# A change to a kernel

A Trainium2 kernel in raw Bass. Each change is traced through the code before it is run; then its result is given, and at the end why.

## The inputs

From the reference program:

~~~python
kernel_name = 'mk_adj_resnorm_d2_adj_r2_bc81e4'
_drawn_inputs = setup_inputs
def setup_inputs(seed: int=0):
    np.random.seed(seed)
    _w = jnp.asarray
    def _rec_inputs():
        import jax
        import jax.numpy as jnp
        _gk = jax.random.key(seed)
        x = -0.0005207 + 1.001 * jax.random.normal(jax.random.fold_in(_gk, 1), (8192, 128), jnp.float32)
        _a = jax.random.bernoulli(jax.random.fold_in(_gk, 2), 0.00195312, (8192, 8192))
        _a = jnp.logical_or(_a, jnp.swapaxes(_a, -1, -2))
        _a = jnp.logical_or(_a, jnp.eye(8192, dtype=bool))
        adj = _a.astype(jnp.int32)
        return (x, adj)
    x, adj = _rec_inputs()
    def _L0_gnn_setup():
        import jax, jax.numpy as jnp
        import numpy as np
        N = 4096
        D_IN = 128
        D_OUT = 128
        NEG_INF = -9000000000000000.0
        key = jax.random.key(seed)
        k1, k2, k3, k4 = jax.random.split(key, 4)
        node_features = jax.random.normal(k1, (N, D_IN), dtype=jnp.float32)
        adjacency_matrix = jax.random.randint(k2, (N, N), 0, 2, dtype=jnp.int32)
        W = jax.random.normal(k3, (D_OUT, D_IN), dtype=jnp.float32) / np.sqrt(D_IN)
        b_W = jnp.zeros((D_OUT,), dtype=jnp.float32)
        a_vec = jax.random.normal(k4, (2 * D_OUT,), dtype=jnp.float32) / np.sqrt(2 * D_OUT)
        b_a = jnp.zeros((1,), dtype=jnp.float32)
        return {'node_features': node_features, 'adjacency_matrix': adjacency_matrix, 'W': W, 'b_W': b_W, 'a_vec': a_vec, 'b_a': b_a}
    _L0_gnn_all = _L0_gnn_setup()
    _L0_gnn_in = {k: v for k, v in _L0_gnn_all.items() if k in ('W', 'b_W', 'a_vec', 'b_a')}
    del _L0_gnn_all
    def _L1_gnn_setup():
        import jax, jax.numpy as jnp
        import numpy as np
        N, IN_DIM, OUT_DIM = (4096, 128, 128)
        NEG_INF = -1000000000.0
        key = jax.random.key(seed)
        k1, k2, k3, k4 = jax.random.split(key, 4)
        X = jax.random.normal(k1, (N, IN_DIM), dtype=jnp.float32)
        A = jax.random.randint(k2, (N, N), 0, 2).astype(jnp.int32)
        W_fc = jax.random.normal(k3, (IN_DIM, OUT_DIM), dtype=jnp.float32) * (1.0 / np.sqrt(IN_DIM))
        b_fc = jnp.zeros((OUT_DIM,), dtype=jnp.float32)
        w_att = jax.random.normal(k4, (2 * OUT_DIM,), dtype=jnp.float32) * (1.0 / np.sqrt(2 * OUT_DIM))
        b_att = jnp.zeros((), dtype=jnp.float32)
        return {'X': X, 'A': A, 'W_fc': W_fc, 'b_fc': b_fc, 'w_att': w_att, 'b_att': b_att}
    _L1_gnn_all = _L1_gnn_setup()
    _L1_gnn_in = {k: v for k, v in _L1_gnn_all.items() if k in ('W_fc', 'b_fc', 'w_att', 'b_att')}
    del _L1_gnn_all
    return {'x': x, 'adj': adj, 'L0_gnn_W': _L0_gnn_in['W'], 'L0_gnn_b_W': _L0_gnn_in['b_W'], 'L0_gnn_a_vec': _L0_gnn_in['a_vec'], 'L0_gnn_b_a': _L0_gnn_in['b_a'], 'L1_gnn_W_fc': _L1_gnn_in['W_fc'], 'L1_gnn_b_fc': _L1_gnn_in['b_fc'], 'L1_gnn_w_att': _L1_gnn_in['w_att'], 'L1_gnn_b_att': _L1_gnn_in['b_att']}
def setup_inputs(seed=0):
    import zlib
    import numpy as np
    out = dict(_drawn_inputs(seed))
    spreads = {'L0_gnn_b_W': (0.0, 0.1), 'L1_gnn_b_fc': (0.0, 0.1)}
    factors = {}
    for name, (base, spread) in spreads.items():
        noise = np.random.default_rng([zlib.crc32(name.encode()), seed]).standard_normal(out[name].shape)
        drawn = base * np.exp(spread * noise) if base else spread * noise
        out[name] = jnp.asarray(drawn.astype(out[name].dtype))
    for name, factor in factors.items():
        out[name] = (out[name] * factor).astype(out[name].dtype)
    return out
~~~

## The kernel

This version passes the check below. Parts that the changes do not touch are left out, as marked.

~~~python
def build_two_layer_gat(nc, x, adj, w0, w0t, b0_col, b0, a12, ba, w1, b1, watt, packer, eye, out):
    import concourse.bass as bass
    from concourse import mybir
    from contextlib import ExitStack
    dt = mybir.dt
    F32, F16, F8 = dt.float32, dt.float16, dt.float8e4
    FLAG = dt.float8e3
    U8, U16, U32, I8, I32 = dt.uint8, dt.uint16, dt.uint32, dt.int8, dt.int32
    ALU, ACT, AX = mybir.AluOpType, mybir.ActivationFunctionType, mybir.AxisListType
    MAX = bass.bass_isa.ReduceOp.max
    ds = bass.ds
    P = 128
    N, D = x.shape
    TILES = N // P
    QUARTERS = 4
    CH = N // QUARTERS
    JQ = CH // P
    JH = TILES // 2
    QK = CH // (2 * P)
    WCOLS = CH // 2
    HALF = D + 1
    COLS = 2 * HALF
# ... lines 23 to 25 left out
    GJ = 8
    NG = TILES // GJ
    SLOPE = 0.2
    EPS = 1e-5
    LO = 2.0 ** 11
    TOP = 2.0 ** 25
    MASK = 0x4040
# ... lines 33 to 39 stand in the diff
    x_tiles = x.rearrange("(k p e) d -> e k p d", p=P, e=2)
    out_tiles = out.rearrange("(k p e) d -> e k p d", p=P, e=2)
    words_dram = nc.dram_tensor("words_dram", (TILES, P, WCOLS), U16, kind="Internal").ap()
    xh_dram = nc.dram_tensor("xh_dram", (TILES, P, 2 * D), F32, kind="Internal").ap()
    def row(dram, t):
        return dram[ds(t, 1)].rearrange("o p d -> p (o d)")
# ... lines 46 to 48 left out
    with ctx:
        def sb(name, shape, dtype):
            return ctx.enter_context(nc.sbuf_tensor(name, shape, dtype))
        def pb(name, shape, dtype):
            return ctx.enter_context(nc.psum_tensor(name, shape, dtype))
        def sem(name):
            return ctx.enter_context(nc.semaphore(name))
        s2_row = sb("s2_row", [P, N], F32)
        wts_pos = sb("wts_pos", [P, TILES, COLS], F16)
        wts_neg = sb("wts_neg", [P, TILES, COLS], F16)
        adj_in = sb("adj_in", [P, QUARTERS, CH], I32)
        h1_all = adj_in[:, :, :].rearrange("p q c -> p (q c)").bitcast(F32).rearrange("p (t d) -> p t d", d=D)
        present = sb("present", [P, QUARTERS, CH], U8)
        words_in = present[:, :, :].rearrange("p q c -> p (q c)").bitcast(U16).rearrange(
            "p (s w) -> p s w", w=WCOLS)
        edges = sb("edges", [P, QUARTERS, CH], U8)
        codes = sb("codes", [P, 2, CH], U8)
        words = sb("words", [P, 2, QK, P], U16)
# ... lines 67 to 73 left out
        XBUFS = 4
        acc = sb("acc", [P, 2, 2 * COLS], F32)
        early = NG // 2
        under_masks = masks[:, 1].rearrange("p a k i -> p (a k i)").bitcast(F32)
        slots_pos = [scratch[:, n % 2, :] for n in range(NG)]
        low_wts = wts_pos[:, :, :].rearrange("p t c -> p (t c)").bitcast(F32)
        slots_neg = [under_masks[:, n * GJ * D:(n + 1) * GJ * D] for n in range(early)] + [
# ... lines 81 to 88 stand in the diff
        num = scratch[:, 0, 6 * D:6 * D + HALF]
        guarded = sb("guarded", [P, HALF], F32)
        pre = scratch[:, 0, 4 * D:6 * D].rearrange("p (b d) -> p b d", b=2)
        w0_sb = sb("w0_sb", [P, D], F32)
        h_rhs = sb("h_rhs", [P, D + 2], F32)
        b0_row = sb("b0_row", [P, D], F32)
        w1_sb = sb("w1_sb", [P, D], F32)
        eye_sb = sb("eye_sb", [P, P], F32)
        rep = sb("rep", [P, P], F32)
        x1T_sb = rep
        ones = w0_sb
        b1_row = sb("b1_row", [P, D], F32)
        wdst_row = sb("wdst_row", [P, D], F32)
        mean_row = sb("mean_row", [P, HALF], F32)
        hsum = h_rhs[:, 0:D]
        a12_sb = sb("a12_sb", [P, 2], F32)
        b0_sb = sb("b0_sb", [P, 1], F32)
        dn = sb("dn", [P, 2, TILES, 2], F16)
        ba_sb = sb("ba_sb", [P, 1], F32)
        s12 = sb("s12", [P, TILES, 2], F32)
        s_dst = sb("s_dst", [P, TILES], F32)
# ... lines 110 to 114 left out
        beta = sb("beta", [P, TILES], F32)
        v = sb("v", [P, 2, TILES], F32)
# ... lines 117 to 123 stand in the diff
        minus_half = sb("minus_half", [P, 1], F32)
        iszero = sb("iszero", [P, 1], F32)
        rden = sb("rden", [P, 2], F32)
# ... lines 127 to 129 left out
        rstd = sb("rstd", [P, 2], F32)
        psum = pb("psum", [P, 8, 512], F32)
# ... lines 132 to 137 stand in the diff
        const_in, eye_in, later_in = sem("const_in"), sem("eye_in"), sem("later_in")
        x_in_landed = [sem(f"x_in_landed{k}") for k in range(XSLOTS)]
        small_done, h_rhs_ready = sem("small_done"), sem("h_rhs_ready")
        xT_done, xT_copied = sem("xT_done"), sem("xT_copied")
        h_done, h_added, h_out = sem("h_done"), sem("h_added"), sem("h_out")
        s2_done, s2_copied = sem("s2_done"), sem("s2_copied")
        setup = sem("setup")
        hmax_in, hmax_out = sem("hmax_in"), sem("hmax_out")
        hsum_done, h_summed = sem("hsum_done"), sem("h_summed")
        bias_ready, rows_in, rows_out, exp_out = sem("bias_ready"), sem("rows_in"), sem("rows_out"), sem("exp_out")
        scaled, s12_made = sem("scaled"), sem("s12_made")
# ... lines 149 to 151 left out
        den_step = sem("den_step")
        adj_landed = [sem(f"adj_landed{q}") for q in range(QUARTERS)]
        present_made, signs_made, branch_made = sem("present_made"), sem("signs_made"), sem("branch_made")
        edges_low, edges_high = sem("edges_low"), sem("edges_high")
        pairs_made, codes_made = sem("pairs_made"), sem("codes_made")
        words_turned = [sem("words_turned0"), sem("words_turned1")]
        words_stored = [sem("words_stored0"), sem("words_stored1")]
        masks_made, acc_done, acc_copied = sem("masks_made"), sem("acc_done"), sem("acc_copied")
        x_res_landed = [sem("x_res_landed0"), sem("x_res_landed1")]
        fold, stats_made, veps_made, rstd_made = sem("fold"), sem("stats_made"), sem("veps_made"), sem("rstd_made")
        x1_made, x1T_done, x1T_copied, h1_done = sem("x1_made"), sem("x1T_done"), sem("x1T_copied"), sem("h1_done")
        h1_biased, h1_made, hsum_added = sem("h1_biased"), sem("h1_made"), sem("hsum_added")
# ... lines 164 to 171 stand in the diff
        fold1, stats1, veps1, rstd1, out_made = sem("fold1"), sem("stats1"), sem("veps1"), sem("rstd1"), sem("out_made")
        out_stored = [sem("out_stored0"), sem("out_stored1")]
        act_passed, dve_passed, pe_passed, sp_passed = sem("act_passed"), sem("dve_passed"), sem("pe_passed"), sem("sp_passed")
        block = ctx.enter_context(nc.Block())
        CONSTS = 6
        LATER = 3
        def product(engine, slot, vkind, g, src):
            return engine.tensor_tensor(
                slot.rearrange("p (j d) -> p j d", d=D), src[:, GJ * g:GJ * (g + 1), :],
                vK[:, vkind, GJ * g:GJ * (g + 1)].unsqueeze(2).to_broadcast([P, GJ, D]), ALU.mult)
        def denominator_columns(engine, wts, vkind, g):
            return engine.tensor_copy(wts[:, GJ * g:GJ * (g + 1), :].rearrange("p j (s c) -> p j s c", s=2)[:, :, :, D],
                                      dn[:, vkind, GJ * g:GJ * (g + 1), :])
        def high_half(wts, slot, g, scale):
            return nc.scalar.mul(wts[:, GJ * g:GJ * (g + 1), 0:D], slot.rearrange("p (j d) -> p j d", d=D), scale)
        def low_half(wts, vkind, slot, g):
            denominator_columns(nc.vector, wts, vkind, g)
# ... lines 189 to 201 stand in the diff
            return masks[:, 1 if isinstance(t, int) and t in (2, 3) else 0, b]
        @block.sync
        def _(sp):
            def load_x(c):
                if c >= XSLOTS:
                    sp.wait_ge(xT_done, c - XSLOTS + 1)
# ... lines 208 to 277 left out
            iteration(1)
            iteration(2)
            with sp.Fori(0, (TILES - 8) // 2) as u:
# ... lines 281 to 288 stand in the diff
                             xh_dram[GJ * g:GJ * (g + 1), :, D:2 * D].rearrange("t p d -> p t d")).then_inc(
                    h1_in[g], 16)
            def load_words(t, b, first=False):
                if not first:
                    sp.wait_ge(any_made, t - 1)
                sp.dma_start(words_in[:, b, :], row(words_dram, t)).then_inc(words_landed[b], 16)
            def load_x1(t, b, first=False):
                if first:
                    sp.wait_ge(fold, STEPS0 * (TILES - 1 + b))
                else:
                    sp.wait_ge(fold1, STEPS1 * (t - 1))
                sp.dma_start(x_res[:, b, :], xh_dram[ds(t, 1), :, 0:D].rearrange(
                    "o p d -> p (o d)")).then_inc(x1_landed[b], 16)
# ... lines 302 to 325 stand in the diff
                    load_words(t + 2, b)
                    load_x1(t, b)
                    store_out(b, u)
            for b in range(2):
                load_x1(TILES - 2 + b, b)
                store_out(b, JH - 2)
# ... lines 332 to 336 left out
        def _(act):
# ... lines 338 to 432 left out
            def iteration(n, u=0, last=False):
                copy_acc(n - 1, u)
                if n >= 3:
                    copy_x1T(n - 2, u)
                if not last:
                    make_present(0, n + 3, u)
                    make_present(1, n + 3, u)
                    make_signs(2, n + 3, u)
                    make_present(2, n + 3, u)
                    make_signs(3, n + 3, u)
                    make_present(3, n + 3, u)
                if n == 2:
                    copy_x1T(0)
            iteration(1)
            iteration(2)
# ... lines 448 to 483 stand in the diff
            nc.vector.memset(minus_half[:, :], -0.5)
            nc.vector.memset(eps[:, :], EPS)
            dve.wait_ge(small_done, 1)
            nc.vector.tensor_copy(h_rhs[:, D:D + 2], small_ps[:, 0:2]).then_inc(h_rhs_ready, 1)
            nc.vector.tensor_tensor(cst[:, 8:9], small_ps[:, 2:3], ba_sb[:, 0:1], ALU.add).then_inc(h_rhs_ready, 1)
# ... lines 489 to 554 left out
            def step(ins):
                steps[0] += 1
                ins.then_inc(setup, 1)
                dve.wait_ge(setup, steps[0])
# ... lines 559 to 572 left out
            def scales(layer_done):
                step(nc.vector.tensor_scalar(cst[:, 5:6], cst[:, 1:2], 1e-30, None, ALU.max))
                step(nc.vector.tensor_scalar(cst[:, 5:6].bitcast(I32), cst[:, 5:6].bitcast(I32), 0x7F800000,
                                             None, ALU.bitwise_and))
                step(nc.vector.reciprocal(cst[:, 6:7], cst[:, 5:6]))
                nc.vector.tensor_scalar(cst[:, 8:9], cst[:, 6:7], 1.0 / N, None, ALU.mult)
                step(nc.vector.tensor_scalar(cst[:, 7:8], cst[:, 6:7], TOP, None, ALU.mult))
            def scaled_v(kinds):
                if 1 in kinds:
                    nc.vector.tensor_scalar(vK[:, 1, :], v[:, 1, :], cst[:, 7:8], None, ALU.mult)
                else:
                    nc.vector.tensor_scalar(vK[:, 1, :], v[:, 0, :], cst[:, 7:8], 1.0 / LO, ALU.mult, ALU.mult)
                nc.vector.tensor_scalar(vK[:, 0, :], v[:, 0, :], cst[:, 7:8], None, ALU.mult).then_inc(scaled, 1)
            def scaled_denominators(kinds):
                for kind in kinds:
                    nc.vector.tensor_scalar(vD[:, kind, :], v[:, kind, :], TOP, None, ALU.mult).then_inc(den_step, 1)
                den_steps[0] += len(kinds)
                dve.wait_ge(den_step, den_steps[0])
            def denominators(kinds):
                for kind in kinds:
                    nc.vector.tensor_scalar(dn[:, kind, :, 0], vD[:, kind, :], 1.0 / LO, None, ALU.mult).then_inc(den_step, 1)
                dve.wait_ge(den_step, den_steps[0] + len(kinds))
                for kind in kinds:
                    nc.vector.scalar_tensor_tensor(dn[:, kind, :, 1], dn[:, kind, :, 0], -LO, vD[:, kind, :],
                                                   ALU.mult, ALU.add).then_inc(den_step, 1)
                den_steps[0] += 2 * len(kinds)
                dve.wait_ge(den_step, den_steps[0])
            def unpack(src, dst, odd):
                for q in range(QUARTERS):
                    left = 6 - 2 * q - odd
                    last = nc.vector.tensor_scalar(
                        dst[:, QK * q:QK * (q + 1)].rearrange("p k i -> p (k i)").bitcast(U16),
                        src.rearrange("p k i -> p (k i)"), abs(left), MASK,
                        ALU.logical_shift_left if left >= 0 else ALU.logical_shift_right, ALU.bitwise_and)
                return last
            def make_masks(n, u=0):
                t, b = 2 * u + n, n % 2
                dve.wait_ge(words_turned[b], 16 * (u + n // 2 + 1))
                if n >= 2:
                    dve.wait_ge(acc_done, t - 1)
                unpack(words[:, b], masks[:, b, 1], 0)
                unpack(words[:, b], masks[:, b, 0], 1).then_inc(masks_made, 1)
            den_steps = [0]
# ... lines 616 to 640 stand in the diff
                chained(nc.vector.bn_stats(bn[:, :], pre[:, b, :]))
                dve.sem_inc(dve_passed, 1)
                nc.vector.bn_aggr(mv[:, b, :], bn[:, :]).then_inc(stats, 1)
            def normalise(t, b, ready, made, stored, nth):
# ... lines 645 to 647 left out
                nc.vector.tensor_scalar(xh[:, b, 0:D], pre[:, b, :], mv[:, b, 0:1], rstd[:, b:b + 1],
                                        ALU.subtract, ALU.mult).then_inc(made, 1)
            def finish_h1(n, u=0):
                t, b = 2 * u + n, n % 2
                dve.wait_ge(h1_done, t + 1)
                if n:
# ... lines 654 to 663 stand in the diff
                    dve.wait_ge(lo_pos, n - 1)
                product(nc.vector, slots_pos[n], 0, g, h_all).then_inc(y_pos, 1)
                if n in neg_on_dve:
                    if n >= early + 2:
                        dve.wait_ge(lo_neg, n - 1)
                    product(nc.vector, slots_neg[n], 1, g, h_all).then_inc(y_neg_dve, 1)
# ... lines 670 to 674 left out
            for n in range(NG):
# ... lines 676 to 688 left out
                if n in (2, 4, 7):
                    make_edges_low((2, 4, 7).index(n) + 1)
                if n == 5:
                    dve.wait_ge(lo_neg, early)
                    make_masks(1)
                dve.wait_ge(hi_pos, n + 1)
# ... lines 695 to 719 stand in the diff
                    finish_h1(0)
            iteration(1)
            iteration(2)
# ... lines 723 to 776 stand in the diff
                for k in range(2):
                    iteration1(2 * u + k + 3, 1 - k, u + 2, 16 * u + 48)
            iteration1(TILES - 1, 1, JH, None, last=True)
            iteration1(TILES, 0, JH, None, last=True)
        @block.gpsimd
        def _(pool):
            pool.wait_ge(hmax_in, CHUNKS + 1)
            nc.gpsimd.partition_all_reduce(cst[:, 0:2], cst[:, 0:2], P, MAX).then_inc(hmax_out, 1)
            def inverse_std(t, b, made, veps_s, done):
                pool.wait_ge(made, t + 1)
                nc.gpsimd.tensor_tensor(veps[:, :], mv[:, b, 1:2], eps[:, :], ALU.add).then_inc(veps_s, 1)
                pool.wait_ge(veps_s, t + 1)
                nc.gpsimd.tensor_tensor(rstd[:, b:b + 1], veps[:, :], minus_half[:, :], ALU.pow).then_inc(done, 1)
            def add_h(t, b):
                pool.wait_ge(h1_made, t + 1)
                nc.gpsimd.tensor_tensor(hsum[:, :], hsum[:, :], xh[:, b, D:2 * D], ALU.add).then_inc(hsum_added, 1)
# ... lines 793 to 798 stand in the diff
                    inverse_std(t, 1 - k, stats_made, veps_made, rstd_made)
                    add_h(t - 1, k)
# ... lines 801 to 822 stand in the diff
        @block.tensor
        def _(pe):
# ... lines 825 to 867 left out
            def multiply(t, b, jobs=()):
# ... lines 869 to 871 left out
                for j in range(TILES):
                    n, j = j, TILES - 1 - j
                    for kind, wts in ((1, wts_neg), (0, wts_pos)):
                        last = nc.tensor.matmul(acc_ps[b][kind][:, 0:COLS], stationary(masks[:, b, kind], j),
# ... lines 876 to 880 left out
            def transpose_x1(t, b):
                pe.wait_ge(x1_made, t + 1)
                nc.tensor.transpose(x1T_ps[:, 0:P], xh[:, b, 0:D], eye_sb[:, :]).then_inc(x1T_done, 1)
            def make_h1(t, older=True):
                pe.wait_ge(x1T_copied, t + 1)
# ... lines 886 to 899 stand in the diff
            pe.wait_ge(h_rhs_ready, 4)
            for j in range(TILES - 1, -1, -1):
                last = nc.tensor.matmul(mean_ps[:, 0:D], ones[:, :], h_all[:, j, :], start=(j == TILES - 1),
                                        stop=(j == 0))
                if j % GJ == 0:
# ... lines 905 to 907 left out
            def share(t, n):
                for j in range(TILES - 1 - GJ * n, TILES - 1 - GJ * (n + 1), -1):
                    for kind, wts in ((1, wts_neg), (0, wts_pos)):
                        last = nc.tensor.matmul(acc_ps[t][kind][:, 0:COLS], stationary(masks[:, t, kind], j),
# ... lines 912 to 915 left out
            for n in range(NG):
                pe.wait_ge(lo_pos, n + 1)
                pe.wait_ge(lo_neg, n + 1)
                done = share(0, n)
                if n == NG - 1:
                    done.then_inc(acc_done, 1)
                if n == late:
                    pe.wait_ge(masks_made, 2)
                    for m in range(late):
                        share(1, m)
# ... lines 926 to 962 stand in the diff
                    multiply1(2 * u + b, b)
def kernel(x, adj, L0_gnn_W, L0_gnn_b_W, L0_gnn_a_vec, L0_gnn_b_a, L1_gnn_W_fc, L1_gnn_b_fc, L1_gnn_w_att,
# ... lines 965 to 982 left out
    ins = [nc.dram_tensor(name, a.shape, mybir.dt.from_np(a.dtype), kind="ExternalInput").ap()
# ... lines 984 to 987 left out
~~~

## The check

Each version is built for the chip and then run in the instruction-level simulator with its race detector on. The run must end, and the outputs must be finite and agree with the reference within bounds. A version can fail by a data race, a semaphore race, a deadlock, NaN or inf, wrong values, a read of memory that it has not written, or a refusal by the build. The simulator fills memory that was never written with NaN and refuses most reads of bytes that still belong to an earlier tile.

## Change 1, to the kernel above

~~~diff
--- before.py
+++ after.py
@@ -33,7 +33,7 @@
     NEG_BYTE = 31
     POS_BITS = 0x20202020
     STEPS0 = 8
-    STEPS1 = 7
+    STEPS1 = 8
     adj_v = adj.rearrange("(k p e) (q c) -> e k p q c", p=P, e=2, q=QUARTERS)
     x_chunks = x.rearrange("(c k p e) d -> c p k (e d)", k=XT // 2, p=P, e=2)
     XSLOTS = 4
@@ -81,8 +81,14 @@
             (low_wts[:, 0:GJ * D], acc[:, :, :].rearrange("p b c -> p (b c)")[:, 0:GJ * D])[n % 2]
             for n in range(early, NG)]
         neg_on_dve = (0, 3, 6)
-        slots1 = [wts_neg[:, :, :].rearrange("p t c -> p (t c)").bitcast(F32)[:, g * GJ * D:(g + 1) * GJ * D]
-                  for g in range(NG)]
+        FIRST = NG - 1
+        TA = GJ * FIRST
+        wts_first = s2_row[:, :].bitcast(F16)[:, 0:TA * COLS].rearrange("p (t c) -> p t c", c=COLS)
+        flat_edges = edges[:, :, :].rearrange("p q c -> p (q c)").bitcast(F32)
+        flat_present = present[:, :, :].rearrange("p q c -> p (q c)").bitcast(F32)
+        slots1 = (flat_edges[:, 0:GJ * D], flat_edges[:, GJ * D:2 * GJ * D], flat_present[:, GJ * D:2 * GJ * D],
+                  codes[:, :, :].rearrange("p b c -> p (b c)").bitcast(F32))
+        y1_on_dve = (0, 1)
         x_res = sb("x_res", [P, 2, D], F32)
         xh = scratch[:, 0, 0:4 * D].rearrange("p (b d) -> p b d", b=2)
         total = scratch[:, 1, 0:COLS]
@@ -117,7 +123,9 @@
         vK = sb("vK", [P, 2, TILES], F32)
         vD = guarded[:, 0:2 * TILES].rearrange("p (k t) -> p k t", k=2)
         chunk_max = sb("chunk_max", [P, CHUNKS], F32)
-        hmax_t = sb("hmax_t", [P, TILES], F32)
+        top = sb("top", [P, 4], F32)
+        k1 = sb("k1", [P, 8], F32)
+        scale_first = sb("scale_first", [P, 1], F32)
         cst = sb("cst", [P, 10], F32)
         sig_bias = sb("sig_bias", [P, 1], F32)
         eps = sb("eps", [P, 1], F32)
@@ -132,6 +140,8 @@
         bank = [psum[:, i, :] for i in range(8)]
         acc_ps = [(bank[0], bank[1]), (bank[2], bank[3])]
         x1T_ps, h1_ps = bank[6], bank[7]
+        top_ps, square_ps = bank[5][:, 0:P], bank[4]
+        acc1_ps = [(bank[0], bank[1]), (bank[2], bank[3]), (bank[4], bank[5])]
         xT_ps, s2_ps, small_ps, mean_ps = bank[0:2], bank[6:8], bank[7], bank[5]
         def h_ps(b):
             return psum[:, 2 + 2 * b:4 + 2 * b, 0:2 * (D + 2)].rearrange("p n (k c) -> p n k c", c=D + 2)
@@ -164,8 +174,9 @@
         xh_stored = [sem("xh_stored0"), sem("xh_stored1")]
         h1_in = [sem(f"h1_in{g}") for g in range(NG)]
         max1_in, max1_out = sem("max1_in"), sem("max1_out")
-        y1, hi1, lo1 = sem("y1"), sem("hi1"), sem("lo1")
-        y1_pool, left1, lo1_pool = sem("y1_pool"), sem("left1"), sem("lo1_pool")
+        y1_dve, y1_act, hi1, lo1 = sem("y1_dve"), sem("y1_act"), sem("hi1"), sem("lo1")
+        shifted, scale_made = sem("shifted"), sem("scale_made")
+        squared, squares_summed, k1_in, k1_out = sem("squared"), sem("squares_summed"), sem("k1_in"), sem("k1_out")
         words_landed = [sem("words_landed0"), sem("words_landed1")]
         any_made, masks1_made, acc1_done, acc1_copied = sem("any_made"), sem("masks1_made"), sem("acc1_done"), sem("acc1_copied")
         x1_landed = [sem("x1_landed0"), sem("x1_landed1")]
@@ -189,13 +200,6 @@
             return nc.vector.scalar_tensor_tensor(
                 wts[:, GJ * g:GJ * (g + 1), HALF:HALF + D], wts[:, GJ * g:GJ * (g + 1), 0:D], -LO,
                 slot.rearrange("p (j d) -> p j d", d=D), ALU.mult, ALU.add)
-        def left_over(wts, slot, g):
-            blocks = slot.rearrange("p (j d) -> p j d", d=D)
-            return nc.gpsimd.tensor_tensor(blocks, blocks, wts[:, GJ * g:GJ * (g + 1), 0:D], ALU.subtract)
-        def low_from_left_over(wts, slot, g):
-            return nc.scalar.mul(wts[:, GJ * g:GJ * (g + 1), HALF:HALF + D], slot.rearrange("p (j d) -> p j d", d=D), LO)
-        pool_groups = [g for g in range(NG) if g % 3 == 2 or g == NG - 1]
-        dve_groups = [g for g in range(NG) if g not in pool_groups]
         def stationary(mask, j):
             return mask[:, j // 2, :].rearrange("p (i e) -> p i e", e=2)[:, :, j % 2].bitcast(F8)
         def mask1(t, b):
@@ -281,8 +285,8 @@
                 for k in range(2):
                     iteration(k + 3, u)
             iteration(TILES - 5)
-            for t in range(TILES - 4, TILES):
-                iteration(t, fed=False, turned=t + 2 < TILES, stored=t + 1 < TILES)
+            for t in range(TILES - 4, TILES - 2):
+                iteration(t, fed=False)
             sp.wait_ge(present_made, 4 * TILES)
             def load_h1(g):
                 sp.dma_start(h1_all[:, GJ * g:GJ * (g + 1), :],
@@ -302,24 +306,26 @@
             def store_out(b, u):
                 sp.wait_ge(out_made, 2 * u + b + 1)
                 sp.dma_start(node_rows(out_tiles, b, u), xh[:, b, 0:D]).then_inc(out_stored[b], 16)
-            for b in range(2):
-                sp.wait_ge(words_stored[b], 16 * JH)
+            for g in range(FIRST):
+                load_h1(g)
+            iteration(TILES - 2, fed=False, turned=False)
             sp.wait_ge(edges_high, TILES)
             for t in range(2):
+                sp.wait_ge(words_stored[t], 16 * JH)
                 load_words(t, t, first=True)
-            sp.wait_ge(xh_stored[0], 16 * (JH - 1))
-            sp.wait_ge(xh_stored[1], 16 * (JH - 1))
-            for g in range(NG - 1):
-                load_h1(g)
+            iteration(TILES - 1, fed=False, turned=False, stored=False)
+            for b in range(2):
+                sp.wait_ge(xh_stored[b], 16 * (JH - 1))
+            sp.dma_start(h1_all[:, TA:TILES - 2, :],
+                         xh_dram[TA:TILES - 2, :, D:2 * D].rearrange("t p d -> p t d")).then_inc(h1_in[FIRST], 16)
+            load_x1(0, 0, first=True)
+            load_words(2, 0)
+            load_words(3, 1)
             for t in range(TILES - 2, TILES):
                 store_xh(t)
             for b in range(2):
                 sp.wait_ge(xh_stored[b], 16 * JH)
-            load_h1(NG - 1)
-            for t in range(2):
-                load_x1(t, t, first=True)
-            for t in (0, 1):
-                load_words(t + 2, t)
+            load_x1(1, 1, first=True)
             with sp.Fori(0, (TILES - 4) // 2) as u:
                 for b in range(2):
                     t = 2 * u + b + 2
@@ -448,36 +454,59 @@
             with act.Fori(0, (TILES - 6) // 2) as u:
                 for k in range(2):
                     iteration(k + 3, u)
-            for t in range(TILES - 3, TILES):
-                iteration(t, last=True)
+            def high_first(g):
+                if g == 0:
+                    act.wait_ge(branch_made, TILES)
+                if g in y1_on_dve:
+                    act.wait_ge(y1_dve, g + 1)
+                else:
+                    act.wait_ge(h1_in[g], 16)
+                    if g >= len(slots1):
+                        act.wait_ge(lo1, g - len(slots1) + 1)
+                    slot = slots1[g % len(slots1)].rearrange("p (j d) -> p j d", d=D)
+                    for j in range(GJ):
+                        last = nc.scalar.mul(slot[:, j, :], h1_all[:, GJ * g + j, :],
+                                             vK[:, 0, GJ * g + j:GJ * g + j + 1])
+                    last.then_inc(y1_act, 1)
+                    act.wait_ge(y1_act, g - len(y1_on_dve) + 1)
+                high_half(wts_first, slots1[g % len(slots1)], g, 1.0 / LO).then_inc(hi1, 1)
+            iteration(TILES - 3, last=True)
+            act.wait_ge(shifted, 1)
+            nc.scalar.activation(v[:, 0, 0:TA], s_dst[:, 0:TA], ACT.Exp, bias=top[:, 1:2]).then_inc(exp_out, 1)
+            for g in y1_on_dve:
+                high_first(g)
+            act.wait_ge(scaled, 2)
+            act.wait_ge(words_turned[1], 16 * JH)
+            high_first(2)
+            iteration(TILES - 2, last=True)
+            high_first(3)
+            high_first(4)
+            iteration(TILES - 1, last=True)
+            high_first(5)
             copy_x1T(TILES - 2)
+            high_first(6)
             copy_acc(TILES - 1)
             copy_x1T(TILES - 1)
-            act.wait_ge(max1_out, 3)
-            nc.scalar.activation(v[:, 0, :], s_dst[:, :], ACT.Exp, bias=cst[:, 3:4]).then_inc(exp_out, 1)
-            def lo_half1(g):
-                act.wait_ge(left1, pool_groups.index(g) + 1)
-                low_from_left_over(wts_pos, slots1[g], g).then_inc(lo1_pool, 1)
-            for g in range(NG):
-                if g in pool_groups:
-                    act.wait_ge(y1_pool, pool_groups.index(g) + 1)
-                    high_half(wts_pos, slots1[g], g, 1.0).then_inc(hi1, 1)
-                else:
-                    act.wait_ge(y1, dve_groups.index(g) + 1)
-                    high_half(wts_pos, slots1[g], g, 1.0 / LO).then_inc(hi1, 1)
-                if g - 1 in pool_groups:
-                    lo_half1(g - 1)
-            lo_half1(NG - 1)
-            def copy_acc1(t, b, older=True):
+            act.wait_ge(shifted, 2)
+            nc.scalar.activation(v[:, 0, TA:TILES], s_dst[:, TA:TILES], ACT.Exp, bias=top[:, 3:4]).then_inc(exp_out, 1)
+            nc.scalar.activation(scale_first[:, :], top[:, 0:1], ACT.Exp, bias=top[:, 3:4]).then_inc(scale_made, 1)
+            act.wait_ge(y1_dve, len(y1_on_dve) + 1)
+            high_half(wts_neg, slots1[0], FIRST, 1.0 / LO).then_inc(hi1, 1)
+            def copy_acc1(n, u=0):
+                t, b = 2 * u + n, n % 2
                 act.wait_ge(acc1_done, t + 1)
-                if older:
+                if n == 0:
+                    act.wait_ge(scale_made, 1)
+                if n >= 2:
                     act.wait_ge(fold1, STEPS1 * (t - 2) + 1)
-                nc.scalar.copy(acc[:, b, 0:COLS], acc_ps[b][0][:, 0:COLS]).then_inc(acc1_copied, 1)
-            copy_acc1(0, 0, older=False)
-            copy_acc1(1, 1, older=False)
-            with act.Fori(1, JH) as u:
-                for b in range(2):
-                    copy_acc1(2 * u + b, b)
+                first, rest = acc1_ps[2 if n == 2 else b]
+                nc.scalar.mul(acc[:, b, 0:COLS], first[:, 0:COLS], scale_first[:, 0:1])
+                nc.scalar.copy(acc[:, b, COLS:2 * COLS], rest[:, 0:COLS]).then_inc(acc1_copied, 1)
+            for t in range(4):
+                copy_acc1(t)
+            with act.Fori(0, (TILES - 4) // 2) as u:
+                for k in range(2):
+                    copy_acc1(k + 4, u)
         @block.vector
         def _(dve):
             nc.vector.memset(sig_bias[:, :], -32.0)
@@ -616,25 +645,23 @@
             scales(0)
             dve.wait_ge(exp_out, 1)
             scaled_v((0, 1))
-            def fold_tile(done, t, b, two_branches, copied, landed, nth, stats):
+            def fold_tile(done, t, b, descale, copied, landed, nth, stats):
                 n = [0]
-                count = STEPS0 if two_branches else STEPS1
+                count = STEPS0
                 def chained(ins):
                     n[0] += 1
                     ins.then_inc(done, 1)
                     dve.wait_ge(done, count * t + n[0])
                 dve.wait_ge(copied, t + 1)
-                src = acc[:, b, 0:COLS]
-                if two_branches:
-                    chained(nc.vector.tensor_tensor(total[:, :], acc[:, b, 0:COLS], acc[:, b, COLS:2 * COLS], ALU.add))
-                    src = total[:, :]
+                chained(nc.vector.tensor_tensor(total[:, :], acc[:, b, 0:COLS], acc[:, b, COLS:2 * COLS], ALU.add))
+                src = total[:, :]
                 chained(nc.vector.scalar_tensor_tensor(num[:, :], src[:, HALF:COLS], 1.0 / LO, src[:, 0:HALF],
                                                        ALU.mult, ALU.add))
                 chained(nc.vector.tensor_scalar(iszero[:, :], num[:, D:HALF], 0.0, None, ALU.is_equal))
                 chained(nc.vector.scalar_tensor_tensor(guarded[:, :], mean_row[:, :], iszero[:, 0:1], num[:, :],
                                                        ALU.mult, ALU.add))
                 chained(nc.vector.reciprocal(rden[:, 0:1], guarded[:, D:HALF]))
-                chained(nc.vector.tensor_scalar(rden[:, 1:2], rden[:, 0:1], cst[:, 5:6], None, ALU.mult))
+                chained(nc.vector.tensor_scalar(rden[:, 1:2], rden[:, 0:1], descale, None, ALU.mult))
                 dve.wait_ge(landed, nth)
                 chained(nc.vector.scalar_tensor_tensor(pre[:, b, :], guarded[:, 0:D], rden[:, 1:2], x_res[:, b, :],
                                                        ALU.mult, ALU.add))
@@ -654,10 +681,10 @@
                     dve.wait_ge(hsum_added, t)
                 nc.vector.tensor_tensor(xh[:, b, D:2 * D], h1_ps[:, 0:D], b1_row[:, :], ALU.add).then_inc(h1_biased, 1)
                 dve.wait_ge(h1_biased, t + 1)
+                if n >= TILES - 2:
+                    nc.vector.tensor_tensor(h1_all[:, n, :], h1_ps[:, 0:D], b1_row[:, :], ALU.add)
                 nc.vector.scalar_tensor_tensor(num[:, 0:D], xh[:, b, D:2 * D], 1.0, wdst_row[:, :], ALU.mult,
-                                               ALU.mult, accum_out=s_dst[:, ds(t, 1)])
-                nc.vector.tensor_reduce(hmax_t[:, ds(t, 1)], xh[:, b, D:2 * D], AX.X, ALU.max,
-                                        apply_absolute_value=True).then_inc(h1_made, 1)
+                                               ALU.mult, accum_out=s_dst[:, ds(t, 1)]).then_inc(h1_made, 1)
             def products(n):
                 g = NG - 1 - n
                 if n >= 2:
@@ -695,25 +722,82 @@
                 low_half(wts_pos, 0, slots_pos[n], g).then_inc(lo_pos, 1)
                 dve.wait_ge(hi_neg, n + 1)
                 low_half(wts_neg, 1, slots_neg[n], g).then_inc(lo_neg, 1)
+            dve.wait_ge(later_in, 16 * LATER)
+            nc.vector.tensor_tensor(b0_row[:, :], w1_sb[:, :], w1_sb[:, :], ALU.mult).then_inc(squared, 1)
             dve.wait_ge(hsum_done, 1)
             nc.vector.memset(mean_row[:, D:HALF], 1.0)
             step(nc.vector.tensor_scalar(mean_row[:, 0:D], mean_ps[:, 0:D], cst[:, 8:9], None, ALU.mult))
-            def iteration(n, u=0, masked=True, coded=True, branched=True):
+            def bound_features():
+                dve.wait_ge(squares_summed, 1)
+                step(nc.vector.tensor_reduce(k1[:, 4:5], square_ps[:, 0:D], AX.X, ALU.max))
+                nc.vector.tensor_scalar(k1[:, 4:5], k1[:, 4:5], float(D), 1e-30, ALU.mult, ALU.max).then_inc(k1_in, 1)
+                nc.vector.tensor_reduce(k1[:, 6:7], b1_row[:, :], AX.X, ALU.max, apply_absolute_value=True)
+            def scale_features():
+                dve.wait_ge(k1_out, 1)
+                step(nc.vector.scalar_tensor_tensor(k1[:, 7:8], k1[:, 5:6], k1[:, 4:5], k1[:, 6:7], ALU.mult, ALU.add))
+                step(nc.vector.tensor_scalar(k1[:, 0:1].bitcast(I32), k1[:, 7:8].bitcast(I32), 0x7F800000,
+                                             None, ALU.bitwise_and))
+                step(nc.vector.reciprocal(k1[:, 1:2], k1[:, 0:1]))
+                nc.vector.tensor_scalar(k1[:, 3:4], k1[:, 1:2], 1.0 / N, None, ALU.mult)
+                step(nc.vector.tensor_scalar(k1[:, 2:3], k1[:, 1:2], TOP, None, ALU.mult))
+            def largest(nth, last):
+                dve.wait_ge(h1_made, last)
+                nc.vector.tensor_reduce(top[:, 2:3], s_dst[:, 0:last], AX.X, ALU.max).then_inc(max1_in, 1)
+            def shift(nth):
+                dve.wait_ge(max1_out, nth)
+                at = 2 * nth - 2
+                step(nc.vector.tensor_reduce(top[:, at:at + 1], top_ps, AX.X, ALU.max))
+                nc.vector.tensor_scalar(top[:, at + 1:at + 2], top[:, at:at + 1], -1.0, None, ALU.mult).then_inc(
+                    shifted, 1)
+            def scaled_v1(first, last):
+                nc.vector.tensor_scalar(vK[:, 0, first:last], v[:, 0, first:last], k1[:, 2:3], None, ALU.mult).then_inc(
+                    scaled, 1)
+            def denominators1(first, last):
+                step(nc.vector.tensor_scalar(vD[:, 0, first:last], v[:, 0, first:last], TOP, None, ALU.mult))
+                step(nc.vector.tensor_scalar(dn[:, 0, first:last, 0], vD[:, 0, first:last], 1.0 / LO, None, ALU.mult))
+                step(nc.vector.scalar_tensor_tensor(dn[:, 0, first:last, 1], dn[:, 0, first:last, 0], -LO,
+                                                    vD[:, 0, first:last], ALU.mult, ALU.add))
+            def product1(g):
+                dve.wait_ge(h1_in[g], 16)
+                product(nc.vector, slots1[0 if g == FIRST else g], 0, g, h1_all).then_inc(y1_dve, 1)
+            def low1(g):
+                dve.wait_ge(hi1, g + 1)
+                low_half(wts_neg if g == FIRST else wts_first, 0, slots1[0 if g == FIRST else g % len(slots1)],
+                         g).then_inc(lo1, 1)
+            def join_words1(t, b, nth):
+                dve.wait_ge(words_landed[b], nth)
+                flat = words[:, b].rearrange("p k i -> p (k i)")
+                nc.vector.scalar_tensor_tensor(flat, words_in[:, b, :], 1, words_in[:, b, :],
+                                               ALU.logical_shift_right, ALU.bitwise_or).then_inc(any_made, 1)
+            def unpack1(t, b, older=False):
+                dve.wait_ge(any_made, t + 1)
+                if older:
+                    dve.wait_ge(acc1_done, t - 1)
+                unpack(words[:, b], mask1(t, b), 0).then_inc(masks1_made, 1)
+            def iteration(n, u=0, masked=True, coded=True, branched=True, beside=(), after=()):
                 t = 2 * u + n
                 if masked:
                     make_masks(n + 1, u)
+                if n == 2:
+                    bound_features()
                 if coded:
                     make_edges_high(n + 2, u)
                     make_codes(n + 2, u)
-                fold_tile(fold, t - 1, 1 - n % 2, True, acc_copied, x_res_landed[(n - 1) % 2],
+                fold_tile(fold, t - 1, 1 - n % 2, cst[:, 5:6], acc_copied, x_res_landed[(n - 1) % 2],
                           16 * (u + (n - 1) // 2 + 1), stats_made)
+                for job in after:
+                    job()
                 if branched:
                     make_branch(n + 3, u)
                 if n >= 2:
                     if n >= 3:
                         finish_h1(n - 2, u)
+                for job in beside:
+                    job()
                 normalise(t - 1, 1 - n % 2, rstd_made, x1_made, xh_stored[(n - 1) % 2],
                           16 * (u + (n - 1) // 2) if n >= 3 else None)
+                if n == 2:
+                    scale_features()
                 if branched:
                     make_edges_low(n + 3, u)
                 if n == 2:
@@ -723,54 +807,51 @@
             with dve.Fori(0, (TILES - 6) // 2) as u:
                 for k in range(2):
                     iteration(k + 3, u)
-            iteration(TILES - 3, branched=False)
-            iteration(TILES - 2, coded=False, branched=False)
-            iteration(TILES - 1, masked=False, coded=False, branched=False)
+            iteration(TILES - 3, branched=False, after=(lambda: largest(1, TA),))
+            shift(1)
+            dve.wait_ge(signs_made, 2 * TILES)
+            dve.wait_ge(exp_out, 2)
+            scaled_v1(0, TA)
+            dve.wait_ge(scaled, 2)
+            product1(0)
+            product1(1)
+            denominators1(0, TA)
+            low1(0)
+            iteration(TILES - 2, coded=False, branched=False, after=(lambda: low1(1), lambda: low1(2)))
+            dve.wait_ge(acc_done, TILES - 1)
+            def masks1_first(t):
+                join_words1(t, t, 16)
+                unpack1(t, t)
+            iteration(TILES - 1, masked=False, coded=False, branched=False,
+                      after=(lambda: masks1_first(0),), beside=(lambda: low1(3),))
+            masks1_first(1)
+            low1(4)
             finish_h1(TILES - 2)
-            def make_masks1(t, b, older=True, nth=None):
-                dve.wait_ge(words_landed[b], nth)
-                flat = words[:, b].rearrange("p k i -> p (k i)")
-                nc.vector.scalar_tensor_tensor(flat, words_in[:, b, :], 1, words_in[:, b, :],
-                                               ALU.logical_shift_right, ALU.bitwise_or).then_inc(any_made, 1)
-                dve.wait_ge(any_made, t + 1)
-                if older:
-                    dve.wait_ge(acc1_done, t - 1)
-                elif t < 2:
-                    dve.wait_ge(acc_done, TILES - 1)
-                unpack(words[:, b], mask1(t, b), 0).then_inc(masks1_made, 1)
-            make_masks1(0, 0, older=False, nth=16)
-            make_masks1(1, 1, older=False, nth=16)
-            fold_tile(fold, TILES - 1, 1, True, acc_copied, x_res_landed[1], 16 * JH, stats_made)
+            low1(5)
+            low1(6)
+            fold_tile(fold, TILES - 1, 1, cst[:, 5:6], acc_copied, x_res_landed[1], 16 * JH, stats_made)
+            join_words1(2, 0, 32)
             normalise(TILES - 1, 1, rstd_made, x1_made, xh_stored[1], 16 * (JH - 1))
+            unpack1(2, 0)
             finish_h1(TILES - 1)
-            dve.wait_ge(h1_made, TILES)
-            nc.vector.tensor_reduce(cst[:, 0:1], s_dst[:, :], AX.X, ALU.max)
-            nc.vector.tensor_reduce(cst[:, 1:2], hmax_t[:, :], AX.X, ALU.max).then_inc(max1_in, 1)
-            dve.wait_ge(max1_out, 1)
-            nc.vector.tensor_scalar(cst[:, 3:4], cst[:, 0:1], -1.0, None, ALU.mult).then_inc(max1_out, 2)
-            scales(1)
-            dve.wait_ge(exp_out, 2)
-            scaled_v((0,))
-            scaled_denominators((0,))
-            dve.wait_ge(scaled, 2)
-            def low1(g):
-                dve.wait_ge(hi1, g + 1)
-                low_half(wts_pos, 0, slots1[g], g).then_inc(lo1, 1)
-            for n, g in enumerate(dve_groups):
-                dve.wait_ge(h1_in[g], 16)
-                product(nc.vector, slots1[g], 0, g, h1_all).then_inc(y1, 1)
-                if n == 0:
-                    denominators((0,))
-                if n:
-                    low1(dve_groups[n - 1])
-            low1(dve_groups[-1])
+            largest(2, TILES)
+            shift(2)
+            dve.wait_ge(exp_out, 3)
+            scaled_v1(TA, TILES)
+            dve.wait_ge(scaled, 3)
+            product1(FIRST)
+            denominators1(TA, TILES)
+            low1(FIRST)
             dve.wait_ge(hsum_done, 2)
-            nc.vector.tensor_scalar(mean_row[:, 0:D], h1_ps[:, 0:D], cst[:, 8:9], None, ALU.mult)
+            nc.vector.tensor_scalar(mean_row[:, 0:D], h1_ps[:, 0:D], k1[:, 3:4], None, ALU.mult)
             def iteration1(t, b, nth, nth_w, last=False, older=True):
-                if not last:
-                    make_masks1(t + 1, 1 - b, older=not isinstance(t, int) or t > 2, nth=nth_w)
-                fold_tile(fold1, t - 1, 1 - b, False, acc1_copied, x1_landed[1 - b], 16 * nth, stats1)
+                if not last and (not isinstance(t, int) or t > 1):
+                    join_words1(t + 1, 1 - b, nth_w)
+                    unpack1(t + 1, 1 - b, older=not isinstance(t, int) or t > 2)
+                fold_tile(fold1, t - 1, 1 - b, k1[:, 0:1], acc1_copied, x1_landed[1 - b], 16 * nth, stats1)
                 normalise(t - 1, 1 - b, rstd1, out_made, out_stored[1 - b], 16 * (nth - 1) if older else None)
+            for b in range(2):
+                dve.wait_ge(xh_stored[b], 16 * JH)
             iteration1(1, 1, 1, 32, older=False)
             iteration1(2, 0, 1, 32, older=False)
             with dve.Fori(0, (TILES - 4) // 2) as u:
@@ -793,6 +874,8 @@
             pool.wait_ge(hsum_done, 1)
             nc.gpsimd.memset(hsum[:, :], 0.0)
             inverse_std(0, 0, stats_made, veps_made, rstd_made)
+            pool.wait_ge(k1_in, 1)
+            nc.gpsimd.tensor_tensor(k1[:, 5:6], k1[:, 4:5], minus_half[:, :], ALU.pow).then_inc(k1_out, 1)
             with pool.Fori(0, (TILES - 2) // 2) as u:
                 for k in range(2):
                     t = 2 * u + k + 1
@@ -801,22 +884,6 @@
             inverse_std(TILES - 1, 1, stats_made, veps_made, rstd_made)
             add_h(TILES - 2, 0)
             add_h(TILES - 1, 1)
-            pool.wait_ge(max1_in, 1)
-            nc.gpsimd.partition_all_reduce(cst[:, 0:2], cst[:, 0:2], P, MAX).then_inc(max1_out, 1)
-            pool.wait_ge(den_step, 7)
-            def subtract1(n):
-                g = pool_groups[n]
-                pool.wait_ge(hi1, g + 1)
-                denominator_columns(nc.gpsimd, wts_pos, 0, g)
-                left_over(wts_pos, slots1[g], g).then_inc(left1, 1)
-            for n, g in enumerate(pool_groups):
-                pool.wait_ge(h1_in[g], 16)
-                product(nc.gpsimd, slots1[g], 1, g, h1_all).then_inc(y1_pool, 1)
-                if n == 1:
-                    pool.wait_ge(den_step, 9)
-                if n:
-                    subtract1(n - 1)
-            subtract1(len(pool_groups) - 1)
             with pool.Fori(0, JH) as u:
                 for b in range(2):
                     inverse_std(2 * u + b, b, stats1, veps1, rstd1)
@@ -886,14 +953,19 @@
                 if older:
                     pe.wait_ge(h1_made, t)
                 nc.tensor.matmul(h1_ps[:, 0:D], x1T_sb[:, :], w1_sb[:, :], start=True, stop=True).then_inc(h1_done, 1)
+            def turn_top(nth):
+                pe.wait_ge(max1_in, nth)
+                nc.tensor.transpose(top_ps, top[:, 2:3].to_broadcast([P, P]), eye_sb[:, :]).then_inc(max1_out, 1)
             def iteration(n, u=0):
                 t, b = 2 * u + n, n % 2
                 jobs = []
                 if n >= 2:
                     at = (44, 56) if n == 2 else (6, 24)
                     jobs += [(at[0], lambda: transpose_x1(t - 2, b)), (at[1], lambda: make_h1(t - 2, older=n > 2))]
+                if n == TILES - 3:
+                    jobs.append((46, lambda: turn_top(1)))
                 if n == TILES - 1:
-                    jobs += [(48, lambda: transpose_x1(t - 1, 1 - b)), (60, lambda: make_h1(t - 1))]
+                    jobs += [(46, lambda: transpose_x1(t - 1, 1 - b)), (56, lambda: make_h1(t - 1))]
                 multiply(t, b, jobs)
             pe.wait_ge(later_in, 16 * LATER)
             pe.wait_ge(h_out, CHUNKS)
@@ -926,37 +998,47 @@
                 if n >= late:
                     done = share(1, n)
             done.then_inc(acc_done, 1)
+            pe.wait_ge(squared, 1)
+            nc.tensor.matmul(square_ps[:, 0:D], ones[:, :], b0_row[:, :], start=True, stop=True).then_inc(squares_summed, 1)
             iteration(2)
-            with pe.Fori(0, (TILES - 4) // 2) as u:
+            with pe.Fori(0, (TILES - 6) // 2) as u:
                 for k in range(2):
                     iteration(k + 3, u)
+            iteration(TILES - 3)
+            iteration(TILES - 2)
             iteration(TILES - 1)
-            transpose_x1(TILES - 1, 1)
-            make_h1(TILES - 1)
-            pe.wait_ge(hsum_added, TILES)
-            pe.wait_ge(h1_made, TILES)
-            nc.tensor.matmul(h1_ps[:, 0:D], ones[:, :], hsum[:, :], start=True, stop=True).then_inc(hsum_done, 1)
-            pe.wait_ge(masks1_made, 2)
-            for g in range(NG):
-                if g in pool_groups:
-                    pe.wait_ge(lo1_pool, pool_groups.index(g) + 1)
-                else:
-                    pe.wait_ge(lo1, dve_groups.index(g) + 1)
-                for b in range(2):
-                    for j in range(GJ * g, GJ * (g + 1)):
-                        done = nc.tensor.matmul(acc_ps[b][0][:, 0:COLS], stationary(mask1(b, b), j),
-                                                wts_pos[:, j, :], start=(j == 0), stop=(j == TILES - 1))
-                    if g == NG - 1:
-                        done.then_inc(acc1_done, 1)
+            def add_mean():
+                pe.wait_ge(hsum_added, TILES)
+                pe.wait_ge(h1_made, TILES)
+                nc.tensor.matmul(h1_ps[:, 0:D], ones[:, :], hsum[:, :], start=True, stop=True).then_inc(hsum_done, 1)
+            def group1(to, mask, wts, g, first, last):
+                for j in range(GJ * g, GJ * (g + 1)):
+                    done = nc.tensor.matmul(to[:, 0:COLS], stationary(mask, j), wts[:, j, :],
+                                            start=(j == GJ * first), stop=(j == GJ * last + GJ - 1))
+                return done
+            between = {(0, 6): lambda: transpose_x1(TILES - 1, 1), (1, 1): lambda: make_h1(TILES - 1),
+                       (1, 3): lambda: turn_top(2), (2, 3): add_mean}
+            for t in range(3):
+                pe.wait_ge(masks1_made, t + 1)
+                if t < 2:
+                    pe.wait_ge(acc_copied, TILES - 1 + t)
+                for g in range(FIRST):
+                    if (t, g) in between:
+                        between[t, g]()
+                    if t == 0:
+                        pe.wait_ge(lo1, g + 1)
+                    group1(acc1_ps[t][0], mask1(t, t % 2), wts_first, g, 0, FIRST - 1)
+            pe.wait_ge(lo1, NG)
+            for t in range(3):
+                group1(acc1_ps[t][1], mask1(t, t % 2), wts_neg, FIRST, FIRST, FIRST).then_inc(acc1_done, 1)
             def multiply1(t, b):
                 pe.wait_ge(masks1_made, t + 1)
                 pe.wait_ge(acc1_copied, t - 1)
                 pe.sem_inc(pe_passed, 1)
-                for j in range(TILES):
-                    last = nc.tensor.matmul(acc_ps[b][0][:, 0:COLS], stationary(mask1(t, b), j),
-                                            wts_pos[:, j, :], start=(j == 0), stop=(j == TILES - 1))
-                last.then_inc(acc1_done, 1)
-            multiply1(2, 0)
+                for g in range(NG):
+                    done = group1(acc1_ps[b][g // FIRST], mask1(t, b), wts_neg if g == FIRST else wts_first, g,
+                                  FIRST if g == FIRST else 0, FIRST if g == FIRST else FIRST - 1)
+                done.then_inc(acc1_done, 1)
             multiply1(3, 1)
             with pe.Fori(2, JH) as u:
                 for b in range(2):
~~~

### Trace

1. Hunks, in order.
- STEPS1 becomes 8. `slots1` moves to edges, present and codes. `wts_first` is placed on `s2_row`.
- `hmax_t` leaves; `top`, `k1` and `scale_first` arrive. New PSUM names use banks 4 and 5. New semaphores appear and the Pool helpers leave.
- SP: the `load_h1` order, word loads and x1 loads move.
- ACT: `high_first`, two exps, `scale_first`, two-part `copy_acc1`.
- DVE: `fold_tile` always sums two parts; `finish_h1` writes `h1_all` for tiles 62 and 63; bound, shift and low steps; a new tail.
- Pool: one pow; the layer 1 products go.
- PE: `turn_top`, the squares matmul, a shorter loop, three interleaved first tiles, split `multiply1`.

2. Sizes. N=8192, TILES=64, GJ=8, NG=8, FIRST=7, TA=56, COLS=258. `wts_first` needs 56*258*2 = 28896 bytes of the 32768 in `s2_row`. One slot is 1024 floats, 4096 bytes. Edges has 8192 bytes (slots 0 and 1), slot 2 is present bytes 4096..8191, and codes has exactly 4096. `words_in` buffers 0 and 1 are present bytes 0..4095, disjoint from slot 2. SBUF shrinks: 256 bytes go, 52 come.

3. Is `s2_row` still read when `wts_first` is written? ACT waits `branch_made >= TILES` in `high_first(0)`, and DVE waits `signs_made >= 2 * TILES` before any `low1`. The bodies of these readers are left out.

4. Are edges, present and codes free? DVE makes edges_high(63) and codes(63) in iteration 61, then issues `product1(0)`. ACT touches slot 2 only after `scaled >= 2`, later on DVE. Slot 3 needs both transposes landed. ACT waits only `words_turned[1] >= 512`; parity 0 is closed through `scaled`, since DVE iteration 61 ran make_masks(62), which waits `words_turned[0]` for 16*32.

5. Slot reuse: g=4, 5, 6 wait lo1 >= 1, 2, 3. Group 7 takes slot 0 after DVE's own low1(4), which followed hi1 >= 5. ACT's half for 7 waits y1_dve >= 3, and two plus one products give that.

6. SP loads h1 groups 0..6 with no `xh_stored` wait. Can row 55 still be in flight? DVE normalise of tile 57 waits xh_stored[1] >= 16*28, that is tiles 1,3,...,55. SP's iteration 61 stores tile 59 by count (waits after iteration 63 expect 31 per parity), so h1_made >= 60 should have been met first. That body is left out. Target `adj_in` is guarded by `present_made >= 256`. Tiles 56..61 load after both `16 * (JH - 1)` waits; 62 and 63 are written by DVE and never loaded, so the regions are disjoint.

7. Does DVE, stopped at `product1(0)`, hold SP? SP needs only h1_made 60, from DVE iteration 61, before its loads. No cycle. PE's `turn_top(1)` in iteration 61 needs max1_in 1, issued after fold(60), which of PE's work needs acc_done 61 only.

8. Iteration 62. ACT reaches it after high_first(2). It copies acc(61) and x1T(60). DVE fold(61) proceeds; low1(1) and low1(2) need hi1 >= 3, present. `acc_done >= 63` needs PE tile 62, whose job make_h1(60) needs x1T copy 61, in ACT iteration 62. That completes.

9. Iteration 63. `masks1_first(0)` needs words_landed[0], loaded by SP before its iteration 63. It writes masks[:,0,0], free by acc_done 63. The `words` buffer was stored by the words_stored wait. low1(3) needs high_first(3), already past. PE job 46 needs x1_made 63, which DVE gives after fold(62); job 56 needs x1T copy 63, which ACT makes after high_first(5), needing lo1 >= 2. No cycle.

10. Tail. DVE low1(6) needs high_first(6), after copy_x1T(62): fine. fold(63) needs acc_done 64. `join_words1(2, 0, 32)` needs SP's load_words(2), which waits fold 504 and any_made 1: both earlier. PE at (0,6) waits x1_made 64, free of lo1 7 matmuls. (1,1) make_h1(63), (1,3) max1_in 2, (2,3) hsum_added 64 and masks1_made 3: each producer is earlier than any DVE wait on PE's later work. unpack1(2) writes masks[:,1,0] after acc_copied 64.

11. PSUM. Banks 0 and 2 are reused after acc_copied 63 and 64. `top_ps` in bank 5 is read in shift(2) before lo1 can be 8, and PE writes bank 5 only after `lo1 >= NG`. Square bank 4 is read in iteration 2, long before tile 2 of layer 1. Each accumulation starts its own bank: j=0 in `[0]`, j=56 in `[1]`, so `first_mm` clears nothing live.

12. Layer 1 steady state. copy_acc1(2) reads banks 4 and 5; multiply1(3) waits acc1_copied 2, multiply1(4) waits 3. ACT makes 4+60 copies. fold1 uses 8 chained steps per tile, matching STEPS1. SP load_x1(2,0) waits 8. Masks: tiles 2 and 3 in masks[:,1], tile 4 in masks[:,0,0] after acc1_done 3. iteration1(1) skips the join since tiles 0..2 are ready; iteration1(2) joins 3 at 32; u=0 joins 4 at 48. Before xh is overwritten, DVE waits `xh_stored` 512 on both; SP gives these without needing fold1.

13. Numbers. A layer-normed row has norm at most about sqrt(128), so |h1| <= sqrt(128*max sum w^2)+max|b|, which k1[7] holds. K is its power of two, so the fp16 high part is under 2^14*2 = 32768. First groups use top0, and `scale_first = exp(top0 - top_all)` is at most 1 and multiplies numerator and denominator columns alike. Descale k1[0] matches; the mean row uses 1/(N*K) with denominator 1. Layer 0 still passes cst[:,5:6], no longer overwritten.

14. Counts: scaled 1,2,3; exp_out 1,2,3; shifted 1,2; max1_out from PE only. PE loop 29 trips covers 3..60, then 61, 62, 63. shift(2) overwrites top[2] after PE has read it. k1[6] is written unsignalled but many signalled DVE steps precede its read.

15. Operands: the transpose input is a stride-zero broadcast in SBUF; the Trainium skill does not say this is barred. A `[P,1]` scale on ACTIVATE is allowed. `b0_row` is overwritten after layer 0's projection; its reader is left out. The squares input sits in SBUF and `ones` is still alive.

16. Weighing: no cycle, uncovered overwrite or scale error appears. The riskiest access is the early write of slots and `wts_first` over layer 0 buffers, closed chiefly by `act.wait_ge(branch_made, TILES)` and `dve.wait_ge(signs_made, 2 * TILES)`, with `act.wait_ge(scaled, 2)` and `act.wait_ge(words_turned[1], 16 * JH)` for slots 2 and 3. The remaining risk lies in unseen lines: readers of `b0_row` and SP's store waits. The forecast is a pass.

Verdict before the run: it passes the check (chance of passing: 77 in 100).

### Result

The version passed the check. It also gave the right result on a Trainium2 chip.

## Why change 1 passed

A near version failed with a data race:

~~~text
PsumBankConflict: PSUM bank conflict (core 0): PE WRITE(psum) and the earlier DVE READ(psum) both use PSUM bank 6, partitions 0-31, and nothing orders them: the earlier instruction is DVE instruction #1691 and engine PE is only synchronized with DVE instructions through #1690.
Prior Instruction I-1700 : DVE TensorReduce wait:S[max1_out]>=1 out=[dt.float32@top_set:[[4, 128], [1, 1]]] in=[dt.float32@psum_set+3328:[[4096, 128], [1, 128]]] op=AluOpType.max axis=AxisListType.X  update:S[setup]++1
[cut]
~~~

From that version to this one:

~~~diff
--- before.py
+++ after.py
@@ -141,5 +141,5 @@
         acc_ps = [(bank[0], bank[1]), (bank[2], bank[3])]
         x1T_ps, h1_ps = bank[6], bank[7]
-        top_ps, square_ps = bank[6][:, 2 * P:3 * P], bank[4]
+        top_ps, square_ps = bank[5][:, 0:P], bank[4]
         acc1_ps = [(bank[0], bank[1]), (bank[2], bank[3]), (bank[4], bank[5])]
         xT_ps, s2_ps, small_ps, mean_ps = bank[0:2], bank[6:8], bank[7], bank[5]
@@ -320,4 +320,6 @@
                          xh_dram[TA:TILES - 2, :, D:2 * D].rearrange("t p d -> p t d")).then_inc(h1_in[FIRST], 16)
             load_x1(0, 0, first=True)
+            load_words(2, 0)
+            load_words(3, 1)
             for t in range(TILES - 2, TILES):
                 store_xh(t)
@@ -325,6 +327,4 @@
                 sp.wait_ge(xh_stored[b], 16 * JH)
             load_x1(1, 1, first=True)
-            for t in (0, 1):
-                load_words(t + 2, t)
             with sp.Fori(0, (TILES - 4) // 2) as u:
                 for b in range(2):
@@ -851,4 +851,6 @@
                 fold_tile(fold1, t - 1, 1 - b, k1[:, 0:1], acc1_copied, x1_landed[1 - b], 16 * nth, stats1)
                 normalise(t - 1, 1 - b, rstd1, out_made, out_stored[1 - b], 16 * (nth - 1) if older else None)
+            for b in range(2):
+                dve.wait_ge(xh_stored[b], 16 * JH)
             iteration1(1, 1, 1, 32, older=False)
             iteration1(2, 0, 1, 32, older=False)
~~~

`top_ps` is where it could most easily have broken: PE writes it in `turn_top` and DVE reads it in `shift`. PSUM has to be ordered by bank, not by address. The Trainium skill's PSUM page says that two engines in one bank and quadrant at once collide, even on disjoint columns.

The near version put `top_ps` at `bank[6][:, 2 * P:3 * P]`, in the bank of `x1T_ps`. The message's offset, 3328 = 6*512 + 256, is that place, and its wait, `max1_out>=1`, marks `shift(1)`. The PE write is likely `transpose_x1(60)`, six multiply steps into PE iteration 62. It waits for `x1_made` 61, which `normalise(60)` gives before DVE reaches `shift(1)`, so nothing orders it after that read.

In `bank[5]`, PE's next write is `turn_top(2)`. It waits for `max1_in` 2, which `largest(2, TILES)` signals behind `shift(1)` and its `step` wait. The write after that is tile 2's last group, behind `pe.wait_ge(lo1, NG)`. DVE reaches that count after `shift(2)`.

The other differing lines close separate risks that the message does not show. The `xh_stored` waits on DVE keep layer 1 from overwriting `xh` while its last stores read it. The earlier `load_words(2, 0)` feeds `join_words1(2, 0, 32)`, which precedes `finish_h1(TILES - 1)`. With the old order a hang is likely (the near version has that order, but its message is the bank conflict; the body of `store_xh` is left out).

The trace in hindsight. The forecast was right. Step 11 came nearest: it closed bank 5 for `shift(2)` with `lo1 >= NG`, but did not take `shift(1)` against the next PE write. That later write, `turn_top(2)`, is ordered by `max1_in` 2. It also makes step 11's "PE writes bank 5 only after `lo1 >= NG`" false as written, since `turn_top(2)` writes bank 5 before that wait. Step 10 closed the word load and step 12 the `xh` overwrite.

Step 7 is false in "SP needs only h1_made 60": SP also waits for `present_made` at 4*64 = 256 before its loads, as step 6 states.

Step 16 ranked the early slots as riskiest, while the near version's run points to the bank of `top_ps`. Steps 3, 6 and 15 rested partly on left-out bodies. The passing run shows no fault in the readers of `b0_row`, the store waits or the broadcast transpose input, and the chip run gave the right result.

To carry over. When a small PSUM scratch result is added, list every PE write to its whole bank after each read by another engine, and find the semaphore that orders that write behind the read; disjoint columns do not help.
